# A change to a kernel

A Trainium2 kernel in raw Bass. Each change is traced through the code before it is run; then its result is given, and at the end why.

## The inputs

The reference program's inputs, by name, type and shape:

~~~text
L0_attn_x: float32 [4, 2048, 256]
L0_attn_Wq: float32 [256, 256]
L0_attn_Wk: float32 [256, 256]
L0_attn_Wv: float32 [256, 256]
L0_attn_Wb: float32 [16, 256]
L0_attn_Wo: float32 [256, 256]
L0_attn_conv_q: float32 [256, 4]
L0_attn_conv_k: float32 [256, 4]
L0_attn_conv_v: float32 [256, 4]
L0_attn_o_norm_w: float32 [16]
L0_ffn_gate_w: float32 [32, 256]
L0_ffn_gate_bias: float32 [32]
L0_ffn_expert_gate: float32 [32, 128, 256]
L0_ffn_expert_up: float32 [32, 128, 256]
L0_ffn_expert_down: float32 [32, 256, 128]
L0_ffn_shared_gate: float32 [256, 256]
L0_ffn_shared_up: float32 [256, 256]
L0_ffn_shared_down: float32 [256, 256]
L1_attn_A_log: float32 [16]
L1_attn_B: float32 [16, 256]
L1_attn_C: float32 [256, 16]
L1_attn_D: float32 [256]
L1_attn_W_delta: float32 [256, 256]
L1_attn_b_delta: float32 [256]
L1_ffn_weight: float32 [256, 256]
L1_ffn_bias: float32 [256]
~~~

## The kernel

This version passes the check below. Parts that the changes do not touch are left out, as marked.

~~~python
import concourse.bass as bass
from concourse import mybir
from contextlib import ExitStack
B, D, H, HD = 4, 256, 16, 16
P = 128
G = D // P
TB = 128
CH = 32
NC = TB // CH
N = B * TB
KC = 4
HIST = KC - 1
E, EG, TOPG, TOPK, SCALING = 32, 4, 2, 8, 2.5
EI = 128
SHARED = 2
NS = 16
QB = 32
TILE = 256
EW = 2 * G * EI + D
F32, I32 = mybir.dt.float32, mybir.dt.int32
ALU, ACT, AX = mybir.AluOpType, mybir.ActivationFunctionType, mybir.AxisListType
# ... lines 22 to 30 left out
        self.sem, self.n = sem, 0
    def did(self, instruction):
        instruction.then_inc(self.sem, 1)
        self.n += 1
    def wait(self, engine, back=0):
        engine.wait_ge(self.sem, self.n - back)
def stages(j, NB):
    on = {s: j + ahead for s, ahead in (("A", 2), ("B", 1), ("C", 0), ("P", -1)) if 0 <= j + ahead < NB}
    if "P" in on and (on["P"] + 1) % (NB // 2) == 0:
        on["H"] = on["P"] // (NB // 2)
    return on
def x_places(NB):
    places, used = {}, [0] * X_BANKS
    for j in range(-2, NB + 1):
        on = stages(j, NB)
        for stage, name in X_ORDER:
            if stage in on:
                bank = sum(used) % X_BANKS
# ... lines 49 to 57 stand in the diff
    HB = NB // HALVES
    CAP = B * T // HALVES + TILE
    NTH = B * T // HALVES * TOPK // TILE + E - 1
    NT = HALVES * NTH
    NQ = -(-NTH // P)
    ROWS = E * CAP + E * TILE
    xs = [nc.dram_tensor(f"scr_xs{h}", [ROWS, D], F32, kind="Internal").ap() for h in range(HALVES)]
    ys = nc.dram_tensor("scr_ys", [NT * TILE, D], F32, kind="Internal").ap()
    x1s = nc.dram_tensor("scr_x1", [NB, P, NC * D], F32, kind="Internal").ap()
    places, x_used = x_places(NB)
    with ExitStack() as ctx:
        first = ctx.enter_context(ExitStack())
        def sb(name, shape, dt=F32):
            return ctx.enter_context(nc.sbuf_tensor(name, shape, dt))
        def sb1(name, shape, dt=F32):
            return first.enter_context(nc.sbuf_tensor(name, shape, dt))
        def sem(name):
            return ctx.enter_context(nc.semaphore(name))
        identity = sb("identity", [P, P])
        w_quant = sb("w_quant", [P, G, D])
        one_col = sb("one_col", [P, 1])
        zero_col = sb("zero_col", [P, 1])
# ... lines 80 to 84 left out
        wsel = sb("wsel", [P, NB, NC, TOPK])
        idx = sb("idx", [P, 2, NC, TOPK], I32)
        idx_y = sb("idx_y", [P, NB, NC, TOPK], I32)
        pos8 = sb("pos8", [P, NB, NC, TOPK])
        steps_y = sb("steps_y", [P, HALVES, E])
        oh2 = sb("oh2", [P, NC, TOPK, E])
        sum2 = sb("sum2", [P, NC, TOPK])
        ones_all = sb("ones_all", [P, P])
        macc = sb("macc", [P, NC + 1, E])
        ecap1 = sb("ecap1", [P, E])
        tile_no = sb("tile_no", [P, NQ])
        tab = sb("tab", [P, HALVES, P], I32)
        ztab = sb("ztab", [P, HALVES, E], I32)
        cnt = sb("cnt", [P, E])
        cnt_i = sb("cnt_i", [P, E], I32)
        ntile = sb("ntile", [P, E])
        t_incl = sb("t_incl", [P, E])
        cmp_t = sb("cmp_t", [P, NQ, E])
        mul_t = sb("mul_t", [P, NQ, E])
        tab_f = sb("tab_f", [P, 2, 4])
        zeros = sb("zeros", [P, 2 * D])
        w_delta = sb("w_delta", [P, G, D])
        w_bs = sb("w_bs", [P, G, 2 * NS])
        w_cs = sb("w_cs", [P, D])
        d_diag = sb("d_diag", [P, G, P])
        bias_row = sb("bias_row", [1, D])
        ones_mean = sb("ones_mean", [P, 2 * NS])
        b_delta = sb("b_delta", [P, G])
        qs = sb("qs", [P, NC * D // QB, 3])
# ... lines 114 to 131 stand in the diff
        sq = sb1("sq", [P, 2 * G, N])
        xn = sq[:, 0:G, :].rearrange("p g (c d) -> p (g c) d", d=D)
        xT = sq[:, G:2 * G, :]
        raw = sb1("raw", [P, 3 * G, B, HIST + TB])
        conv = sb1("conv", [P, 3 * G, N])
        beta = sb1("beta", [P, G, N])
        nq = sb1("nq", [P, 2, 2, G, N])
        kne = sb1("kne", [P, 2, G, N])
        kt = sb1("kt", [P, 2, G, NC, B, 2 * HD])
        bv = sb1("bv", [P, 2, G, NC, B, 2 * HD])
        a_c = sb1("a_c", [P, CH, 2 * H])
        tu = sb1("tu", [P, 2, CH, CH])
        tmp = sb1("tmp", [P, 2 * 240])
        tt = sb1("tt", [P, 2, CH, 2 * H])
        pt = sb1("pt", [P, 2, NC, H, CH])
        r_sb = sb1("r_sb", [P, D])
        u_sb = sb1("u_sb", [P, D])
        s_sb = sb1("s_sb", [P, G, B, 2 * HD])
        o = sb1("o", [P, 2, G, NC, B, 2 * HD])
# ... lines 151 to 154 left out
        xT1 = sb1("xT1", [P, G, N])
        silu_s = sb1("silu_s", [P, N])
        h_s = sb1("h_s", [P, SHARED, N])
# ... lines 158 to 173 left out
        oh1 = sq_o[:].rearrange("p (c k e) -> p c k e", c=NC, k=TOPK)
# ... lines 175 to 177 left out
        wr = sb("wr", [P, NW, EW])
        xT2 = sb("xT2", [P, 2, G, TILE])
        sg2 = sb("sg2", [P, 2, TILE])
        h2 = sb("h2", [P, 2, TILE])
        y2 = sb("y2", [P, NY, 2, D])
        NG = 6
        yg = sb("yg", [P, NG, TOPK, D])
# ... lines 185 to 200 left out
        ps = ctx.enter_context(nc.psum_tensor("ps", [P, 8, 512], F32))
# ... lines 202 to 211 left out
        s_init = sem("s_init")
# ... lines 213 to 266 left out
        s_x3 = [sem(f"s_x3{n}") for n in range(3)]
        s_yg = [sem(f"s_yg{n}") for n in range(NG)]
        s_comb = sem("s_comb")
        s_3t = sem("s_3t")
        s_3te = sem("s_3te")
        s_dp = sem("s_dp")
        s_spi = sem("s_spi")
        s_sp = sem("s_sp")
        s_bx = sem("s_bx")
        s_da = sem("s_da")
        s_hs = sem("s_hs")
        s_y = sem("s_y")
        s_yadd = sem("s_yadd")
        s_qt = sem("s_qt")
        s_qte = sem("s_qte")
        s_q = sem("s_q")
        s_fin = sem("s_fin")
        s_store = sem("s_store")
        s_d3, s_dq = sem("s_d3"), sem("s_dq")
# ... lines 286 to 295 stand in the diff
        def filled(engine, name, i):
            bank, use = places[name, i]
            engine.wait_ge(s_xf[bank], use + 1)
            return bank
        def emptied(engine, name, i):
            bank, use = places[name, i]
            engine.wait_ge(s_xe[bank], use + 1)
        def quad(b):
            return slice(32 * b, 32 * b + 32)
        def by_quadrant(dram, sbuf):
            for b in range(B):
                yield dram[b].rearrange("(c t) d -> t c d", t=CH), sbuf[quad(b)]
        @block.sync
        def _(sp):
            for dst, src in constants:
                sp.dma_start(dst, src).then_inc(s_const, 16)
            def load_x(i):
                if i:
                    sp.wait_ge(s_xn["pre"], i)
# ... lines 315 to 328 left out
            for h in range(HALVES):
                for n in range(E):
                    sp.dma_start(xs[h][E * CAP + n * TILE:E * CAP + (n + 1) * TILE, :]
                                 .rearrange("(p r) d -> p (r d)", r=2), zeros[:]).then_inc(s_zero, 16)
            def clear_ends(h):
                sp.wait_ge(s_ztab, h + 1)
                for e in range(E):
                    at = sp.value_load(ztab[0:1, h, e:e + 1], min_val=0, max_val=ROWS - TILE)
                    sp.dma_start(xs[h][bass.ds(at, TILE), :].rearrange("(p r) d -> p (r d)", r=2), zeros[:])\
# ... lines 338 to 347 left out
            sp.wait_ge(s_tab, HALVES)
            sp.wait_ge(s_zero, 16 * 2 * HALVES * E)
            for n in range(2):
                sp.wait_ge(s_scat[n], 16 * NC * TOPK * NB // 2)
            for i in range(NT):
                h, n = i // NTH, i % NTH
                at = sp.value_load(tab[n // P:n // P + 1, h, n % P:n % P + 1], min_val=0, max_val=ROWS - TILE)
                if i >= NX:
                    sp.wait_ge(s_2t, i - NX + 1)
                sp.dma_start(xt[:, i % NX].rearrange("p r d -> p (r d)"),
                             xs[h][bass.ds(at, TILE), :].rearrange("(p r) d -> p (r d)", r=2))\
# ... lines 359 to 363 left out
                sp.dma_start(wr[:, i % NW, :], wexp[bass.ds(e, 1), :, :].rearrange("o p w -> p (o w)"))\
# ... lines 365 to 381 left out
        def _(pool):
            for i in range(NB):
                pool.wait_ge(s_idx, i + 1)
                for c in range(NC):
                    for k in range(TOPK):
# ... lines 387 to 389 left out
            for i in range(NT):
                pool.wait_ge(s_2ye, i + 1)
                pool.dma_start(ys[i * TILE:(i + 1) * TILE, :].rearrange("(p r) d -> p (r d)", r=2),
# ... lines 393 to 396 left out
            for i in range(NB):
                for c in range(NC):
# ... lines 399 to 401 left out
                    for k in range(TOPK):
# ... lines 403 to 406 left out
        def _(pe):
            pe.wait_ge(s_const, ALL_CONST)
            pe.wait_ge(s_ready, 1)
            for g in range(G):
                for n in range(G):
                    last = pe.transpose(ps[:, g, n * P:(n + 1) * P],
                                        qa0[:, n * D + g * P:n * D + (g + 1) * P], identity[:])
                last.then_inc(s_wqp, 1)
            pe.wait_ge(s_wq, 2)
            pe.matmul(ps[:, ST, 0:D], identity[:], zeros[:, 0:D], start=True, stop=True)
# ... lines 417 to 423 left out
            def turn_rows(name, i, src):
                for g in range(G):
                    bank = into(f"{name}{g}", i)
                    for c in range(NC):
                        last = pe.transpose(ps[:, bank, c * P:(c + 1) * P], src[:, c, g * P:(g + 1) * P],
                                            identity[:])
                    done(last, bank)
            def pairs(i, c):
# ... lines 432 to 434 left out
                for b in range(B):
                    for e in range(2):
                        for g in range(G):
                            at = slice(c * P + 32 * b, c * P + 32 * b + 32)
                            for q in range(4):
                                last = pe.matmul(ps[quad(q), AP + g, b * 128 + e * 64:b * 128 + e * 64 + 64],
                                                 kne[quad(q), e, g, at], nq[quad(q), i % 2, :, g, at],
                                                 start=True, stop=True)
                last.then_inc(s_ap, 1)
            def from_state(j, c):
# ... lines 445 to 450 left out
                for kind, bank in ((0, RU), (1, QP)):
                    for g in range(G):
                        for b in range(B):
# ... lines 454 to 460 left out
            def solved(j, c):
# ... lines 462 to 464 left out
                for u in range(H):
                    for q in range(4):
                        last = pe.matmul(ps[quad(q), RU, D + u * HD:D + (u + 1) * HD],
                                         tt[quad(q), c // 2, :, (c % 2) * H + u],
                                         r_sb[quad(q), u * HD:(u + 1) * HD], start=True, stop=True)
                last.then_inc(s_tr, 1)
            def to_state(j, c):
# ... lines 472 to 474 left out
                for g in range(G):
                    for b in range(B):
# ... lines 477 to 483 left out
                for u in range(H):
                    for q in range(4):
                        last = pe.matmul(ps[quad(q), QP, D + u * HD:D + (u + 1) * HD],
                                         pt[quad(q), j % 2, c, u, :],
                                         u_sb[quad(q), u * HD:(u + 1) * HD], start=True, stop=True)
# ... lines 489 to 500 left out
            def norms(i, *ns):
                for n in ns:
                    bank = into(f"NORM{n}", i)
                    pe.wait_ge(s_sq, 4 * i + n + 1)
                    done(pe.matmul(ps[:, bank, :], ones_head[:], sq[:, n, :], start=True, stop=True), bank)
            def attention(p):
                pe.wait_ge(s_oT, p + 1)
                for m in range(2):
                    bank = into(f"WO{m}", p)
                    for c in (2 * m, 2 * m + 1):
                        for k in range(G):
                            last = pe.matmul(ps[:, bank, (c % 2) * D:(c % 2 + 1) * D], oT[:, k, c * P:(c + 1) * P],
                                             w_o[:, k, :], start=k == 0, stop=k == G - 1)
                    done(last, bank)
            def logits(p):
                pe.wait_ge(s_xn["route"], p + 1)
                turn_rows("RT", p, xn_r[:, p % 2])
                bank = into("LG", p)
                emptied(pe, "RT0", p)
                emptied(pe, "RT1", p)
                for c in range(NC):
                    for k in range(G):
# ... lines 523 to 532 stand in the diff
                emptied(pe, "SU0", p)
                emptied(pe, "SU1", p)
                for m in range(2):
                    bank = into(f"SD{m}", p)
# ... lines 537 to 543 stand in the diff
                bank = into("RK", p)
                pe.matmul(ps[:, bank, 0:NC * E], before[:], took[:].rearrange("p c e -> p (c e)"),
                          start=True, stop=False)
                done(pe.matmul(ps[:, bank, 0:NC * E], ones_all[:], macc[:, 0:NC, :].rearrange("p c e -> p (c e)"),
                               start=False, stop=True), bank)
            def tables(h):
                bank = into("CN", h)
                done(pe.matmul(ps[:, bank, 0:E], ones_all[:], macc[:, NC, :], start=True, stop=True), bank)
                pe.wait_ge(s_tabf, h + 1)
                bank = into("TB", h)
                done(pe.transpose(ps[0:8, bank, 0:P], tab_f[:].rearrange("p w q -> p (w q)"), identity[:]), bank)
            for j in range(-2, NB + 1):
                on = stages(j, NB)
                a, b_, p = on.get("A"), on.get("B"), on.get("P")
                A, Bs, C, Ps = a is not None, b_ is not None, "C" in on, p is not None
                if C:
                    from_state(j, 0)
                if Bs:
# ... lines 562 to 577 left out
                if Ps:
                    attention(p)
                if C:
                    from_state(j, 1)
                if Bs:
                    pairs(b_, 3)
                if A:
                    project(a, 3, 4)
                if C:
                    solved(j, 1)
                if A:
                    project(a, 5)
                if C:
                    to_state(j, 1)
                if A:
                    project(a, 6, 7)
                if Ps:
                    logits(p)
# ... lines 596 to 608 stand in the diff
                    shared_down(p)
                if A:
                    norms(a, 0, 1)
                if C:
                    from_state(j, 3)
                if A:
                    norms(a, 2, 3)
                if C:
                    solved(j, 3)
                if Ps:
                    ranks(p)
                if C:
                    to_state(j, 3)
                if "H" in on:
                    tables(on["H"])
            for bank in range(2):
                pe.wait_ge(s_xe[bank], x_used[bank])
            def turn_tile(i):
# ... lines 627 to 629 left out
                for k in range(G):
                    for r in range(2):
                        last = pe.transpose(ps[:, i % 2, k * TILE + r * P:k * TILE + (r + 1) * P],
                                            xt[:, i % NX, r, k * P:(k + 1) * P], identity[:])
                last.then_inc(s_2t, 1)
            def up_tile(i):
# ... lines 636 to 639 left out
                for half in range(2):
                    for k in range(G):
                        at = half * G * EI + k * EI
                        last = pe.matmul(ps[:, 2 + i % 2, half * TILE:(half + 1) * TILE], wr[:, i % NW, at:at + EI],
                                         xT2[:, i % 2, k, :], start=k == 0, stop=k == G - 1)
                last.then_inc(s_2g, 1)
            def down_tile(i):
# ... lines 647 to 649 left out
                for r in range(2):
                    last = pe.matmul(ps[:, 4 + i % 2, r * D:(r + 1) * D], h2[:, i % 2, r * P:(r + 1) * P],
                                     wr[:, i % NW, 2 * G * EI:], start=True, stop=True)
                last.then_inc(s_2y, 1)
            pe.wait_ge(s_tab, HALVES)
# ... lines 655 to 663 left out
            def deltas(i):
# ... lines 665 to 667 left out
                for g in range(G):
                    if i:
                        pe.wait_ge(s_3te, 2 * (i - 1) + g + 1)
                    for c in range(NC):
                        last = pe.transpose(ps[:, g, c * P:(c + 1) * P], xa[:, c, g * P:(g + 1) * P], identity[:])
# ... lines 673 to 676 left out
                for g in range(G):
                    for k in range(G):
                        last = pe.matmul(ps[:, 2 + g, :], w_delta[:, k, g * P:(g + 1) * P], xT3[:, k, :],
# ... lines 680 to 683 left out
                for b in range(B):
                    for k in range(G):
                        pe.matmul(ps[quad(b), 4, TB:2 * TB], w_bs[:, k, :],
                                  xT3[:, k, :].rearrange("p (c b t) -> p b c t", c=NC, b=B)[:, b],
                                  start=k == 0, stop=k == G - 1)
            def mean_delta(i):
                pe.wait_ge(s_sp, 4 * (i + 1))
                for b in range(B):
                    for n in range(4):
                        last = pe.matmul(ps[quad(b), 4, 0:TB], ones_mean[:],
                                         sq3[:, n, :].rearrange("p (c b t) -> p b c t", c=NC, b=B)[:, b],
                                         start=n == 0, stop=n == 3)
                last.then_inc(s_bx, 1)
            def skips(i):
# ... lines 698 to 700 left out
                for m in range(2):
                    for c in (2 * m, 2 * m + 1):
                        for k in range(G):
                            at = (c % 2) * D + k * P
                            pe.matmul(ps[:, 5 + m, at:at + P], xT3[:, k, c * P:(c + 1) * P], d_diag[:, k, :],
                                      start=c % 2 == 0 and k == 0, stop=False, skip_group_check=True)
            def outputs(i):
                pe.wait_ge(s_hs, i + 1)
                for m in range(2):
                    for c in (2 * m, 2 * m + 1):
                        for b in range(B):
                            last = pe.matmul(ps[quad(b), 5 + m, (c % 2) * D:(c % 2 + 1) * D],
                                             hs[quad(b), c * CH:(c + 1) * CH], w_cs[quad(b), :],
                                             start=False, stop=True, skip_group_check=True)
                last.then_inc(s_y, 1)
            def quant(i):
                pe.wait_ge(s_xn["quant"], i + 1)
                for g in range(G):
                    bank = (7, 5)[g]
                    for c in range(NC):
                        last = pe.transpose(ps[:, bank, c * P:(c + 1) * P], xq[:, c, g * P:(g + 1) * P], identity[:])
                    last.then_inc(s_qt, 1)
                pe.wait_ge(s_qte, 2 * (i + 1))
                for m in range(2):
                    for c in (2 * m, 2 * m + 1):
# ... lines 726 to 728 left out
                        last = pe.matmul(ps[:, 6 + m, (c % 2) * D:(c % 2 + 1) * D], ones_all[0:1, :], bias_row[0:1, :],
# ... lines 730 to 741 left out
        def _(act):
# ... lines 743 to 745 left out
            def empty(name, i, dst, func=ACT.Copy, **more):
                bank = filled(act, name, i)
                src = ps[:, bank, :]
                if len(dst.shape) == 3:
                    src = src.rearrange("p (c d) -> p c d", c=dst.shape[1])
# ... lines 751 to 756 left out
            def key_halves(i):
# ... lines 758 to 760 left out
                for e in range(2):
                    nc.scalar.activation(kne[:, e], conv[:, G:2 * G, :], ACT.Copy, scale=par[:, e:e + 1])\
# ... lines 763 to 772 left out
            def raws(i, *ns):
                for n in ns:
# ... lines 775 to 779 left out
                    nc.scalar.activation(raw[:, n, :, HIST:].rearrange("p b (c t) -> p c b t", c=NC),
                                         ps[:, bank, :].rearrange("p (c b t) -> p c b t", c=NC, b=B), ACT.Copy)\
# ... lines 782 to 812 left out
            def inverses(p):
                act.wait_ge(s_ored, p + 1)
                nc.scalar.activation(o_rs[:], o_rs[:], ACT.Ln, bias=eps_col[:], scale=1.0 / HD).then_inc(s_oln, 1)
                act.wait_ge(s_oln, p + 1)
                nc.scalar.activation(o_rs[:], o_rs[:], ACT.Exp, scale=-0.5).then_inc(s_orn, 1)
            def halves(name, i, dst):
                for g in range(G):
                    empty(f"{name}{g}", i, dst[:, g, :])
# ... lines 821 to 824 left out
            def gate(p, n):
                if n:
                    emptied(act, f"SU{n - 1}", p)
                empty(f"SG{n}", p, silu_s[:], ACT.Silu)
            act.wait_ge(s_ready, 1)
            for j in range(-2, NB + 1):
                on = stages(j, NB)
                a, b_, p = on.get("A"), on.get("B"), on.get("P")
# ... lines 833 to 839 left out
                if A:
                    halves("XT", a, xT)
# ... lines 842 to 857 left out
                if Ps:
                    halves("RT", p, xT1)
# ... lines 860 to 872 left out
            for i in range(NT):
# ... lines 874 to 876 left out
                nc.scalar.activation(sg2[:, i % 2, :], ps[:, 2 + i % 2, 0:TILE], ACT.Silu).then_inc(s_2s, 1)
# ... lines 878 to 882 left out
            def delta(i):
# ... lines 884 to 888 left out
                for g in range(G):
# ... lines 890 to 892 left out
                    nc.scalar.activation(sq3[:, g, :], ps[:, 2 + g, :], ACT.Abs, bias=b_delta[:, g:g + 1])\
                        .then_inc(s_spi, 1)
                    nc.scalar.activation(sq3[:, 2 + g, :], ps[:, 2 + g, :], ACT.Relu, bias=b_delta[:, g:g + 1])\
# ... lines 896 to 920 left out
        def _(dve):
            V = nc.vector
            sA, sB, sP, sT, s3, sQ, sI = (Steps(s) for s in (s_dA, s_dB, s_dP, s_dT, s_d3, s_dq, s_init))
            def norm_stats(src, ph, st):
# ... lines 925 to 930 left out
                V.tensor_scalar(std[ph][:], mv[ph][:, :, 1], 1e-5, None, ALU.add).then_inc(s_var[ph], 1)
            def normalize(dst, src, ph, i, st):
# ... lines 933 to 935 left out
                for c in range(NC):
                    last = V.tensor_scalar(dst[:, c, :], src[:, c, :], mv[ph][:, c, 0:1],
                                           std[ph][:, c:c + 1], ALU.subtract, ALU.mult)
# ... lines 939 to 941 left out
            def quantize(qa, qb, qc, n, st):
# ... lines 943 to 948 left out
                st.did(V.tensor_reduce(qs[:, 0:n, 0], blk(qb), AX.X, ALU.max))
                st.wait(dve)
                st.did(V.tensor_scalar(qs[:, 0:n, 1], qs[:, 0:n, 0], 1.0 / 7.5, 1e-30, ALU.mult, ALU.max))
# ... lines 952 to 954 left out
                st.did(V.tensor_tensor(blk(qb), blk(qa), per_block(2), ALU.mult))
# ... lines 956 to 958 left out
                st.did(V.tensor_scalar(qc, qc, 1.0, STEP_MAGIC, ALU.max, ALU.mult))
                st.wait(dve)
                st.did(V.tensor_tensor(qa, qb, qc, ALU.add))
                st.wait(dve)
                st.did(V.tensor_tensor(qa, qa, qc, ALU.subtract))
                st.wait(dve)
                st.did(V.tensor_tensor(qb, qa, qb, ALU.subtract))
                st.wait(dve)
                st.did(V.scalar_tensor_tensor(qb, qb, 16 * STEP_MAGIC, qc, ALU.mult, ALU.is_equal))
                st.wait(dve)
                st.did(V.tensor_tensor(qb, qb, qc, ALU.mult))
                st.wait(dve)
                st.did(V.scalar_tensor_tensor(qa, qb, -1.0 / (8 * STEP_MAGIC), qa, ALU.mult, ALU.add))
                st.wait(dve)
                return V.tensor_tensor(blk(qa), blk(qa), per_block(1), ALU.mult)
            V.memset(zeros[:], 0.0).then_inc(s_init, 1)
            sI.n = 1
            sI.did(V.memset(raw[:, :, :, TB:TB + HIST], 0.0))
            sI.did(V.memset(eps_col[:], 1e-6))
            sI.did(V.memset(one_col[:], 1.0))
            sI.did(V.memset(zero_col[:], 0.0))
            sI.did(V.memset(ones_all[:], 1.0))
            sI.did(V.memset(least_col[:], 1e-12))
            sI.did(V.memset(less_col[:], -1e-12))
            sI.did(V.memset(macc[:], 0.0))
            sI.did(V.memset(tab_f[:], 0.0))
            V.memset(s_sb[:], 0.0).then_inc(s_sev, 1)
            dve.wait_ge(s_const, ALL_CONST)
            dve.wait_ge(s_aneg, 1)
# ... lines 988 to 993 stand in the diff
                dve.wait_ge(s_x, 64 * (i + 1))
                norm_stats(x_in, "pre", sA)
            def pre_rows(i):
                normalize(xn, x_in, "pre", i, sA).then_inc(s_xn["pre"], 1)
            def tap(i, n, k):
                if k == 0:
                    emptied(dve, f"PROJ{n}", i)
                else:
                    tapped[n]()
                dst = conv[:, n, :].rearrange("p (c b t) -> p c b t", c=NC, b=B)
                src = raw[:, n, :, k:k + TB].rearrange("p b (c t) -> p c b t", c=NC)
                for c in range(NC):
                    last = V.scalar_tensor_tensor(dst[:, c], src[:, c], conv_w[:, n // G, n % G, k:k + 1], dst[:, c],
                                                  ALU.mult, ALU.add)
                    if c < NC - 1:
                        sA.did(last)
                if k < HIST - 1:
                    sA.did(last)
                    at = sA.n
                    tapped[n] = lambda: dve.wait_ge(s_dA, at)
# ... lines 1014 to 1020 left out
            def products(i):
# ... lines 1022 to 1024 left out
                sA.did(V.scalar_tensor_tensor(nq[:, i % 2, 1], conv[:, 0:G, :], HD ** -0.5, sq[:, 0:G, :],
                                              ALU.mult, ALU.mult))
                V.tensor_tensor(conv[:, G:2 * G, :], conv[:, G:2 * G, :], sq[:, G:2 * G, :], ALU.mult)\
# ... lines 1028 to 1031 left out
                sA.did(V.scalar_tensor_tensor(nq[:, i % 2, 0], conv[:, G:2 * G, :], -1.0, beta[:], ALU.mult, ALU.mult))
                dve.wait_ge(s_silu, 6 * (i + 1))
                V.tensor_tensor(conv[:, 2 * G:3 * G, :], conv[:, 2 * G:3 * G, :], beta[:], ALU.mult)\
# ... lines 1035 to 1042 left out
            def pair_tiles(i, c):
# ... lines 1044 to 1048 left out
                got = ps[:, AP:AP + G, :].rearrange("p g (u k t) -> p (g u) k t", k=2, t=CH)
                sB.did(V.tensor_tensor(a_c[:, :, (c % 2) * H:(c % 2 + 1) * H].rearrange("p t u -> p u t"),
                                       got[:, :, 0, :], m_strict[:].unsqueeze(1).broadcast_to([P, H, CH]), ALU.mult))
                V.tensor_tensor(pt[:, i % 2, c], got[:, :, 1, :], m_incl[:].unsqueeze(1).broadcast_to([P, H, CH]),
                                ALU.mult).then_inc(s_apf, 1)
# ... lines 1054 to 1057 left out
            def solve_diagonal():
                sB.wait(dve)
                flat = tu[:].rearrange("p s i k -> p (s i k)").rearrange("p (s r) -> p s r", s=2)
                sT.did(V.memset(flat[:, :, 0:CH * CH:CH + 1], 1.0))
            def solve(j0, j1):
                for j in range(j0, j1):
                    rows = CH - 1 - j
                    part = tmp[:, 0:2 * rows * j].rearrange("p (s i k) -> p s i k", s=2, k=j)
                    sT.wait(dve)
                    sT.did(V.tensor_tensor(part, tu[:, :, j + 1:, j:j + 1].broadcast_to([P, 2, rows, j]),
                                           tu[:, :, j:j + 1, 0:j].broadcast_to([P, 2, rows, j]), ALU.mult))
                    sT.wait(dve)
                    sT.did(V.tensor_tensor(tu[:, :, j + 1:, 0:j], tu[:, :, j + 1:, 0:j], part, ALU.add))
# ... lines 1071 to 1077 left out
            def right_side(j, c):
# ... lines 1079 to 1081 left out
                V.tensor_tensor(r_sb[:].rearrange("p (g n) -> p g n", g=G),
                                ps[:, RU, 0:D].rearrange("p (g n) -> p g n", g=G),
                                bv[:, j % 2, :, c].rearrange("p g b m -> p g (b m)"), ALU.add).then_inc(s_rev, 1)
            def new_state(j, c):
# ... lines 1086 to 1088 left out
                V.tensor_tensor(s_sb[:].rearrange("p g b m -> p (g b) m"),
                                ps[:, ST, 0:D].rearrange("p (n m) -> p n m", m=2 * HD),
                                s_mask[:].unsqueeze(1).broadcast_to([P, G * B, 2 * HD]), ALU.mult).then_inc(s_sev, 1)
                dve.wait_ge(s_pu, n + 1)
                V.tensor_reduce(o[:, j % 2, :, c].rearrange("p g b m -> p g (b m)"),
                                ps[:, QP, :].rearrange("p (k g x) -> p g x k", k=2, g=G), AX.X, ALU.add)\
                    .then_inc(s_oev, 1)
            def head_sums(p):
                dve.wait_ge(s_osq, p + 1)
                V.tensor_reduce(o_rs[:], sq_o[:].rearrange("p (n d) -> p n d", d=HD), AX.X, ALU.add)\
                    .then_inc(s_ored, 1)
            def head_norm(p):
                dve.wait_ge(s_orn, p + 1)
                flat = o[:, p % 2].rearrange("p g c b m -> p (g c b m)")
                rows = flat.rearrange("p (n d) -> p n d", d=HD)
                V.tensor_tensor(rows, rows, o_rs[:].unsqueeze(2).broadcast_to([P, NC * H, HD]), ALU.mult)\
# ... lines 1105 to 1109 left out
            def residual(p):
                row = x_res[:].rearrange("p (m two) d -> p m (two d)", two=2)
                dve.wait_ge(s_xres, 64 * (p + 1))
                for m in range(2):
                    bank = filled(dve, f"WO{m}", p)
                    V.tensor_tensor(row[:, m], row[:, m], ps[:, bank, :], ALU.add).then_inc(s_xe[bank], 1)
# ... lines 1116 to 1118 left out
            def route_rows(p):
                if p >= 2:
                    dve.wait_ge(s_scat[p % 2], 16 * NC * TOPK * (p // 2))
                normalize(xn_r[:, p % 2], x_res, "route", p, sP).then_inc(s_xn["route"], 1)
            def choose(p):
                st = sP
                emptied(dve, "LG", p)
                st.did(V.tensor_tensor(choice[:], scores[:], gbias_row[:].unsqueeze(1).broadcast_to([P, NC, E]),
                                       ALU.add))
# ... lines 1128 to 1133 left out
                st.did(V.tensor_tensor(gsum[:], top_g[:, :, :, 0], top_g[:, :, :, 1], ALU.add))
# ... lines 1135 to 1140 left out
                st.did(V.tensor_tensor(cmp2[:], cmp2[:], lower_tri[:].unsqueeze(1).broadcast_to([P, NC, EG, EG]),
                                       ALU.mult))
                st.wait(dve)
                st.did(V.tensor_tensor(cmp1[:], cmp1[:], cmp2[:], ALU.add))
                st.wait(dve)
                st.did(V.tensor_reduce(gmask[:], cmp1[:], AX.X, ALU.add))
                st.wait(dve)
                st.did(V.tensor_scalar(gmask[:], gmask[:], float(TOPG), None, ALU.is_lt))
                st.wait(dve)
                grouped = choice[:].rearrange("p c (g s) -> p (c g) s", s=S)
                st.did(V.tensor_tensor(grouped, grouped, gmask[:].rearrange("p c g -> p (c g)").unsqueeze(2)
                                       .broadcast_to([P, NC * EG, S]), ALU.mult))
                st.wait(dve)
                st.did(V.tensor_scalar(choice[:], choice[:], 0.0, None, ALU.add))
# ... lines 1155 to 1165 left out
                for c in range(NC):
                    last = V.tensor_tensor(macc[:, c + 1, :], macc[:, c, :], took[:, c, :], ALU.add)
# ... lines 1168 to 1171 left out
                st.did(V.tensor_tensor(gw[:], took[:], scores[:], ALU.mult))
                st.wait(dve)
                st.did(V.tensor_reduce(wsum[:], gw[:], AX.X, ALU.add))
                st.wait(dve)
                st.did(V.tensor_scalar(wsum[:], wsum[:], 1e-20, None, ALU.add))
# ... lines 1177 to 1179 left out
                st.did(V.scalar_tensor_tensor(gw[:], gw[:], SCALING, wsum[:].unsqueeze(2).broadcast_to([P, NC, E]),
                                              ALU.mult, ALU.mult))
            def slots(p):
                st = sP
                bank = filled(dve, "RK", p)
                V.tensor_tensor(posv[:], ps[:, bank, 0:NC * E].rearrange("p (c e) -> p c e", c=NC),
                                ecap1[:].unsqueeze(1).broadcast_to([P, NC, E]), ALU.add).then_inc(s_xe[bank], 1)
                emptied(dve, "RK", p)
                st.did(V.tensor_tensor(posv[:], posv[:], took[:], ALU.mult))
# ... lines 1189 to 1192 left out
                st.did(V.tensor_scalar(idx[:, p % 2], pos8[:, p], -1.0, None, ALU.add))
                st.did(V.tensor_tensor(oh1, posv[:].unsqueeze(2).broadcast_to([P, NC, TOPK, E]),
                                       pos8[:, p].unsqueeze(3).broadcast_to([P, NC, TOPK, E]), ALU.is_equal))
                st.wait(dve)
                st.did(V.tensor_tensor(oh1, oh1, gw[:].unsqueeze(2).broadcast_to([P, NC, TOPK, E]), ALU.mult))
                st.wait(dve)
                V.tensor_reduce(wsel[:, p], oh1, AX.X, ALU.add).then_inc(s_idx, 1)
            def gated(p, n):
                emptied(dve, f"SG{n}", p)
                bank = filled(dve, f"SU{n}", p)
                V.tensor_tensor(h_s[:, n, :], silu_s[:], ps[:, bank, :], ALU.mult).then_inc(s_xe[bank], 1)
            def shared_rows(p):
                row = x_res[:].rearrange("p (m two) d -> p m (two d)", two=2)
                for m in range(2):
                    bank = filled(dve, f"SD{m}", p)
                    V.tensor_tensor(row[:, m], row[:, m], ps[:, bank, :], ALU.add).then_inc(s_xe[bank], 1)
# ... lines 1209 to 1211 left out
            def tables(h):
# ... lines 1213 to 1217 left out
                V.scalar_tensor_tensor(ztab[:, h], cnt[:], -1.0, ecap1[:], ALU.add, ALU.add).then_inc(s_ztab, 1)
                st.did(V.tensor_scalar(cnt_i[:], cnt[:], float(TILE - 1), None, ALU.add))
# ... lines 1220 to 1225 left out
                st.did(V.tensor_scalar(steps_y[:, h, 1:], ntile[:, 0:E - 1], float(TILE), -float(CAP),
                                       ALU.mult, ALU.add))
                st.did(V.tensor_tensor_scan(t_incl[:], ones_all[:, 0:E], ntile[:], zero_col[:], ALU.mult, ALU.add))
                st.wait(dve)
                upto = t_incl[:].unsqueeze(1).broadcast_to([P, NQ, E])
                st.did(V.tensor_tensor(cmp_t[:], upto, tile_no[:].unsqueeze(2).broadcast_to([P, NQ, E]), ALU.is_le))
                st.wait(dve)
                st.did(V.tensor_reduce(tab_f[:, 1, 0:NQ], cmp_t[:], AX.X, ALU.add))
                st.did(V.tensor_tensor(mul_t[:], cmp_t[:], upto, ALU.mult))
                st.wait(dve)
                st.did(V.tensor_reduce(tab_f[:, 0, 0:NQ], mul_t[:], AX.X, ALU.max))
                st.wait(dve)
                st.did(V.tensor_tensor(tab_f[:, 0, 0:NQ], tile_no[:], tab_f[:, 0, 0:NQ], ALU.subtract))
                st.wait(dve)
                st.did(V.tensor_scalar(tab_f[:, 0, 0:NQ], tab_f[:, 0, 0:NQ], float(TILE), None, ALU.mult))
                st.wait(dve)
                st.did(V.scalar_tensor_tensor(tab_f[:, 0, 0:NQ], tab_f[:, 1, 0:NQ], float(CAP), tab_f[:, 0, 0:NQ],
                                              ALU.mult, ALU.add))
                st.wait(dve)
                V.tensor_scalar(tab_f[:, 1, 0:NQ], tab_f[:, 1, 0:NQ], float(E - 1), None, ALU.min).then_inc(s_tabf, 1)
# ... lines 1246 to 1249 left out
            for j in range(-2, NB + 1):
                on = stages(j, NB)
                a, b_, p = on.get("A"), on.get("B"), on.get("P")
# ... lines 1253 to 1328 left out
            def rows_of_y(p):
                h = p // HB
                st = s3
                shape = [P, NC, TOPK, E]
                st.did(V.tensor_tensor(oh2[:], pos8[:, p].unsqueeze(3).broadcast_to(shape),
                                       ecap1[:].unsqueeze(1).unsqueeze(1).broadcast_to(shape), ALU.is_ge))
                st.wait(dve)
                st.did(V.tensor_tensor(oh2[:], oh2[:], steps_y[:, h].unsqueeze(1).unsqueeze(1).broadcast_to(shape),
                                       ALU.mult))
                st.wait(dve)
                st.did(V.tensor_reduce(sum2[:], oh2[:], AX.X, ALU.add))
                st.wait(dve)
                V.scalar_tensor_tensor(idx_y[:, p], sum2[:], float(h * NTH * TILE - 1), pos8[:, p], ALU.add, ALU.add)\
# ... lines 1342 to 1344 left out
            for i in range(NT):
# ... lines 1346 to 1350 left out
                V.tensor_tensor(h2[:, i % 2, :], sg2[:, i % 2, :], ps[:, 2 + i % 2, TILE:2 * TILE], ALU.mult)\
# ... lines 1352 to 1354 left out
            def combine(i, c):
                n = NC * i + c
                dve.wait_ge(s_yg[n % NG], 16 * TOPK * (n // NG + 1))
# ... lines 1358 to 1360 left out
                for k in range(TOPK):
                    if k:
                        s3.wait(dve)
                    last = V.scalar_tensor_tensor(row, yg[:, n % NG, k, :], wsel[:, i, c, k:k + 1], row,
                                                  ALU.mult, ALU.add)
                    if k < TOPK - 1:
# ... lines 1367 to 1375 left out
            def scan(i):
                dve.wait_ge(s_da, 2 * (i + 1))
                sQ.did(V.tensor_tensor(d_bx[:], d_all[:], ps[:, 4, TB:2 * TB], ALU.mult))
# ... lines 1379 to 1381 left out
                V.tensor_tensor_scan(hs[:], d_a[:], d_bx[:], h_last[:], ALU.mult, ALU.add).then_inc(s_hs, 1)
                dve.wait_ge(s_hs, i + 1)
                sQ.did(V.tensor_copy(h_last[:], hs[:, TB - 1:TB]))
            def add(i):
                row = x3[:, i % 3].rearrange("p (m two) d -> p m (two d)", two=2)
                dve.wait_ge(s_y, i + 1)
                for m in range(2):
                    sQ.did(V.tensor_tensor(row[:, m], row[:, m], ps[:, 5 + m, :], ALU.add))
# ... lines 1390 to 1398 left out
            def finish(i):
                row = x3[:, i % 3].rearrange("p (m two) d -> p m (two d)", two=2)
                dve.wait_ge(s_q, i + 1)
                for m in range(2):
                    last = V.tensor_tensor(row[:, m], row[:, m], ps[:, 6 + m, :], ALU.add)
# ... lines 1404 to 1406 left out
            for c in range(NC):
                combine(0, c)
            tail_means(0)
            tail_rows(0)
            for i in range(NB):
                scan(i)
                more = i + 1 < NB
                if more:
                    combine(i + 1, 0)
                    combine(i + 1, 1)
                add(i)
                if more:
                    combine(i + 1, 2)
                    combine(i + 1, 3)
                quant(i)
                if more:
                    tail_means(i + 1)
                    tail_rows(i + 1)
# ... lines 1425 to 1430 stand in the diff
    def halves(w):
        return np.ascontiguousarray(w.T.reshape(G, P, -1).transpose(1, 0, 2))
    def expert(gate, up, down):
# ... lines 1434 to 1450 stand in the diff
        "x": a["L0_attn_x"],
        "wproj": np.ascontiguousarray(np.stack([halves(w) for w in proj], 2)),
        "wo": halves(a["L0_attn_Wo"]),
# ... lines 1454 to 1472 stand in the diff
        "onorm": np.tile(a["L0_attn_o_norm_w"], P // HD)[:, None],
# ... lines 1474 to 1486 stand in the diff
           for n, v in arrays.items()}
    out = nc.dram_tensor("out", a["L0_attn_x"].shape, F32, kind="ExternalOutput").ap()
    network_kernel(nc, **aps, out=out)
    r = run_bass_kernel_spmd(nc, [{f"in_{n}": v for n, v in arrays.items()}], core_ids=[0])
    return r.results[0]["out"]
~~~

## The check

Each version is built for the chip and then run in the instruction-level simulator with its race detector on. The run must end, and the outputs must be finite and agree with the reference within bounds. A version can fail by a data race, a semaphore race, a deadlock, NaN or inf, wrong values, a read of memory that it has not written, or a refusal by the build. The simulator fills memory that was never written with NaN and refuses most reads of bytes that still belong to an earlier tile.

## Change 1, to the kernel above

~~~diff
--- before.py
+++ after.py
@@ -49,9 +49,8 @@
                 places[name, on[stage]] = bank, used[bank]
                 used[bank] += 1
     return places, used
-def network_kernel(nc, x, wproj, wo, wdelta, wb_state, wgate, wc_state, wsg, wsu, wsd, wexp, wquant,
-                   ident, heads, mean, ddiag, brow, gbrow, convw, onorm, alog, bdelta, lower,
-                   strict, incl, smask, parity, ltri, ecap, tiles, out):
+def network_kernel(nc, x, wproj, wo, wdelta, wb_state, wgate, wc_state, wshared, wexp, wquant, sel,
+                   ident, heads, mean, drow, brow, gbrow, convw, onorm, alog, bdelta, lower, out):
     T = x.shape[1]
     NB = T // TB
     HALVES = 2
@@ -114,18 +113,19 @@
         w_proj = sb1("w_proj", [P, G, 4, D])
         w_o = sb1("w_o", [P, G, D])
         w_gate = sb1("w_gate", [P, G, E])
-        w_sg = sb1("w_sg", [P, G, SHARED * EI])
-        w_su = sb1("w_su", [P, G, SHARED * EI])
-        w_sd = sb1("w_sd", [P, SHARED, D])
+        w_shared = sb1("w_shared", [P, SHARED, EW])
         ones_head = sb1("ones_head", [P, P])
         gbias_row = sb1("gbias_row", [P, E])
         conv_w = sb1("conv_w", [P, 3, G, KC])
         o_norm = sb1("o_norm", [P, 1])
         lower_tri = sb1("lower_tri", [P, EG, EG])
+        eye = sb1("eye", [P, CH])
+        caps = sb1("caps", [P, E])
         m_strict = sb1("m_strict", [P, CH])
         m_incl = sb1("m_incl", [P, CH])
         s_mask = sb1("s_mask", [P, 2 * HD])
         par = sb1("par", [P, 2])
+        upto = sb1("upto", [P, P])
         before = sb1("before", [P, P])
         x_in = sb1("x_in", [P, NC, D])
         x_res = sb1("x_res", [P, NC, D])
@@ -286,10 +286,11 @@
         constants = ((qa0.rearrange("p (o d) -> p o d", d=D), wquant), (identity[:], ident), (a_log[:], alog),
                      (o_norm[:], onorm), (w_proj[:], wproj), (conv_w[:], convw), (ones_head[:], heads),
                      (w_o[:], wo), (w_gate[:], wgate), (gbias_row[:], gbrow), (lower_tri[:], lower),
-                     (w_sg[:], wsg), (w_su[:], wsu), (w_sd[:], wsd), (m_strict[:], strict), (m_incl[:], incl),
-                     (s_mask[:], smask), (par[:], parity), (before[:], ltri), (ecap1[:], ecap),
-                     (tile_no[:], tiles), (w_delta[:], wdelta), (w_bs[:], wb_state), (w_cs[:], wc_state),
-                     (d_diag[:], ddiag), (bias_row[:], brow), (ones_mean[:], mean), (b_delta[:], bdelta))
+                     (w_shared[:], wshared), (w_delta[:], wdelta), (w_bs[:], wb_state),
+                     (d_diag[:].rearrange("p k d -> p (k d)"), drow), (bias_row[:], brow[0:1, :]),
+                     (ones_mean[:], mean), (b_delta[:], bdelta))
+        constants += tuple((w_cs[32 * b:32 * b + 32, :], wc_state[32 * b:32 * b + 32, b * D:(b + 1) * D])
+                           for b in range(B))
         ALL_CONST = 16 * len(constants)
         CHUNKS = NC * NB
         block = ctx.enter_context(nc.Block())
@@ -523,10 +524,11 @@
                         last = pe.matmul(ps[:, bank, c * E:(c + 1) * E], xT1[:, k, c * P:(c + 1) * P],
                                          w_gate[:, k, :], start=k == 0, stop=k == G - 1)
                 done(last, bank)
-            def shared_up(p, name, weights, n):
+            def shared_up(p, name, part, n):
                 bank = into(f"{name}{n}", p)
                 for k in range(G):
-                    last = pe.matmul(ps[:, bank, :], weights[:, k, n * EI:(n + 1) * EI], xT1[:, k, :],
+                    at = part * G * EI + k * EI
+                    last = pe.matmul(ps[:, bank, :], w_shared[:, n, at:at + EI], xT1[:, k, :],
                                      start=k == 0, stop=k == G - 1)
                 done(last, bank)
             def shared_down(p):
@@ -537,7 +539,7 @@
                     for c in (2 * m, 2 * m + 1):
                         for n in range(SHARED):
                             last = pe.matmul(ps[:, bank, (c % 2) * D:(c % 2 + 1) * D], h_s[:, n, c * P:(c + 1) * P],
-                                             w_sd[:, n, :], start=n == 0, stop=n == SHARED - 1)
+                                             w_shared[:, n, 2 * G * EI:], start=n == 0, stop=n == SHARED - 1)
                     done(last, bank)
             def ranks(p):
                 pe.wait_ge(s_took, p + 1)
@@ -596,13 +598,13 @@
                 if C:
                     from_state(j, 2)
                 if Ps:
-                    shared_up(p, "SG", w_sg, 0)
-                    shared_up(p, "SU", w_su, 0)
+                    shared_up(p, "SG", 0, 0)
+                    shared_up(p, "SU", 1, 0)
                 if C:
                     solved(j, 2)
                 if Ps:
-                    shared_up(p, "SG", w_sg, 1)
-                    shared_up(p, "SU", w_su, 1)
+                    shared_up(p, "SG", 0, 1)
+                    shared_up(p, "SU", 1, 1)
                 if C:
                     to_state(j, 2)
                 if Ps:
@@ -988,6 +990,24 @@
             sI.did(V.tensor_scalar(a_neg[:], a_neg[:], -1.0, None, ALU.mult))
             for g in range(G):
                 sI.did(V.tensor_scalar(w_o[:, g, :], w_o[:, g, :], o_norm[:], None, ALU.mult))
+                sI.did(V.tensor_tensor(d_diag[:, g, :], d_diag[:, g, :], identity[:], ALU.mult))
+            sI.did(V.tensor_reduce(eye[:], identity[:].rearrange("p (q t) -> p t q", t=CH), AX.X, ALU.add))
+            sI.did(V.tensor_reduce(s_mask[:], ones_head[:].rearrange("p (q t) -> p t q", t=2 * HD), AX.X, ALU.add))
+            sI.did(V.tensor_tensor_scan(upto[:], ones_all[:], identity[:], zero_col[:], ALU.mult, ALU.add))
+            sI.did(V.memset(caps[:], float(CAP)))
+            sI.wait(dve)
+            sI.did(V.tensor_tensor_scan(m_incl[:], ones_all[:, 0:CH], eye[:], zero_col[:], ALU.mult, ALU.add))
+            sI.did(V.tensor_copy(par[:], s_mask[:].rearrange("p (e m) -> p e m", e=2)[:, :, 0]))
+            sI.did(V.tensor_tensor(before[:], upto[:], identity[:], ALU.subtract))
+            sI.did(V.tensor_reduce(tile_no[:, 0:1], upto[:], AX.X, ALU.add))
+            sI.did(V.tensor_tensor_scan(ecap1[:], ones_all[:, 0:E], caps[:], zero_col[:], ALU.mult, ALU.add))
+            sI.wait(dve)
+            sI.did(V.tensor_tensor(m_strict[:], m_incl[:], eye[:], ALU.subtract))
+            sI.did(V.tensor_scalar(tile_no[:, 0:1], tile_no[:, 0:1], -1.0, float(P), ALU.mult, ALU.add))
+            sI.did(V.tensor_scalar(ecap1[:], ecap1[:], 1.0 - CAP, None, ALU.add))
+            sI.wait(dve)
+            for n in range(1, NQ):
+                sI.did(V.tensor_scalar(tile_no[:, n:n + 1], tile_no[:, 0:1], float(n * P), None, ALU.add))
             sI.wait(dve)
             quantize(qa0, qb0, qc0, G * D // QB, sI).then_inc(s_ready, 1)
             def pre_means(i):
@@ -1425,6 +1445,7 @@
                 finish(i)
 def kernel(**inputs):
     import numpy as np
+    import ml_dtypes
     import concourse.bacc as bacc
     from concourse.bass_utils import run_bass_kernel_spmd
     a = {k: np.asarray(v) for k, v in inputs.items()}
@@ -1434,17 +1455,11 @@
         return np.concatenate([halves(gate).reshape(P, -1), halves(up).reshape(P, -1), down.T], 1)
     proj = [a["L0_attn_Wq"], a["L0_attn_Wk"], a["L0_attn_Wv"], np.repeat(a["L0_attn_Wb"], HD, 0)]
     L1B = np.concatenate([a["L1_attn_B"]] * 2, 0)
-    ct = np.zeros((B, 32, D), np.float32)
-    ct[:, 0:NS] = a["L1_attn_C"].T
+    ct = np.zeros((B, 32, B, D), np.float32)
+    for b in range(B):
+        ct[b, 0:NS, b] = a["L1_attn_C"].T
+    sg, su, sd = a["L0_ffn_shared_gate"], a["L0_ffn_shared_up"], a["L0_ffn_shared_down"]
     eye = np.eye(P, dtype=np.float32)
-    T = a["L0_attn_x"].shape[1]
-    HALVES = 2
-    CAP = B * T // HALVES + TILE
-    NQ = -(-(B * T // HALVES * TOPK // TILE + E - 1) // P)
-    ddiag = np.zeros((P, G, P), np.float32)
-    ddiag[np.arange(P), :, np.arange(P)] = a["L1_attn_D"].reshape(G, P).T
-    at = np.arange(P)
-    step = np.arange(CH)
     def rows(v):
         return np.ascontiguousarray(np.broadcast_to(v, (P,) + v.shape))
     arrays = {
@@ -1454,19 +1469,21 @@
         "wdelta": halves(a["L1_attn_W_delta"]),
         "wb_state": halves(L1B),
         "wgate": halves(a["L0_ffn_gate_w"]),
-        "wc_state": ct.reshape(P, D),
-        "wsg": halves(a["L0_ffn_shared_gate"]),
-        "wsu": halves(a["L0_ffn_shared_up"]),
-        "wsd": np.ascontiguousarray(a["L0_ffn_shared_down"].T.reshape(SHARED, EI, D).transpose(1, 0, 2)),
+        "wc_state": ct.reshape(P, B * D),
+        "wshared": np.ascontiguousarray(np.stack(
+            [expert(sg[n * EI:(n + 1) * EI], su[n * EI:(n + 1) * EI], sd[:, n * EI:(n + 1) * EI])
+             for n in range(SHARED)], 1)),
         "wexp": np.ascontiguousarray(np.stack(
             [expert(a["L0_ffn_expert_gate"][e], a["L0_ffn_expert_up"][e], a["L0_ffn_expert_down"][e])
              for e in range(E)])),
         "wquant": np.ascontiguousarray(a["L1_ffn_weight"].reshape(G, P, D).transpose(1, 0, 2)),
+        "sel": np.ascontiguousarray(np.tile(np.repeat(np.eye(E), P, 1).reshape(E, E, P), (3, 1, 1))
+                                    .astype(ml_dtypes.bfloat16)),
         "ident": eye,
         "heads": np.kron(np.eye(P // HD), np.ones((HD, HD))).astype(np.float32),
         "mean": np.full((P, 2 * NS), 1.0 / D, np.float32),
-        "ddiag": ddiag,
-        "brow": a["L1_ffn_bias"][None],
+        "drow": rows(a["L1_attn_D"]),
+        "brow": rows(a["L1_ffn_bias"]),
         "gbrow": rows(a["L0_ffn_gate_bias"]),
         "convw": np.ascontiguousarray(np.stack(
             [a[f"L0_attn_conv_{n}"].reshape(G, P, KC) for n in "qkv"], 0).transpose(2, 0, 1, 3)),
@@ -1474,13 +1491,6 @@
         "alog": np.tile(a["L1_attn_A_log"], P // NS)[:, None],
         "bdelta": np.ascontiguousarray(a["L1_attn_b_delta"].reshape(G, P).T),
         "lower": rows(np.tril(np.ones((EG, EG), np.float32), -1)),
-        "strict": (step[None, :] > at[:, None] % CH).astype(np.float32),
-        "incl": (step[None, :] >= at[:, None] % CH).astype(np.float32),
-        "smask": (np.arange(2 * HD)[None, :] // HD == at[:, None] // HD % 2).astype(np.float32),
-        "parity": (np.arange(2)[None, :] == at[:, None] // HD % 2).astype(np.float32),
-        "ltri": (at[:, None] < at[None, :]).astype(np.float32),
-        "ecap": rows((np.arange(E) * CAP + 1).astype(np.float32)),
-        "tiles": (np.arange(NQ)[None, :] * P + at[:, None]).astype(np.float32),
     }
     nc = bacc.Bacc("TRN2", target_bir_lowering=False, num_devices=1)
     aps = {n: nc.dram_tensor(f"in_{n}", v.shape, mybir.dt.from_np(v.dtype), kind="ExternalInput").ap()
~~~

### Trace

1. The hunks, in order.
 - Signature: drops `wsg, wsu, wsd, ddiag, strict, incl, smask, parity, ltri, ecap, tiles` and gains `wshared, sel, drow`.
 - SBUF: `w_shared [P, 2, 768]` replaces `w_sg`, `w_su` and `w_sd`. New buffers are `eye [P,32]`, `caps [P,32]` and `upto [P,128]`.
 - Constants: one load of `w_shared`, a row load into `d_diag`, row 0 of `brow`, and four `w_cs` loads. Seven table loads are removed. `ALL_CONST` follows the tuple length.
 - PE: `shared_up` and `shared_down` index `w_shared`. The callers pass `part` 0 or 1.
 - DVE start-up: builds `d_diag`, `eye`, `s_mask`, `upto`, `caps`, `m_incl`, `par`, `before`, `tile_no`, `ecap1` and `m_strict` under `s_init`.
 - Host: new `ct`, `wshared`, `sel`, `drow` and `brow`. The old tables are dropped.

2. Signature and constants. Is every parameter supplied and every buffer loaded? The keys `wshared`, `sel`, `drow` and `brow` are all in `arrays`. `sel` is bf16 of shape (96, 32, 128) and no printed line reads it. Every load uses `s_const` with 16 each, and `ALL_CONST = 16 * len(constants)` is set after `constants += tuple(...)`, so the four `w_cs` loads are counted. `w_cs[32b:32b+32]` for b = 0..3 covers all 128 partitions. This closes at the `ALL_CONST` line.

3. `w_cs` values. `ct[b, 0:NS, b] = C.T` is reshaped to (128, 1024). For b = 2, rows 64..95 and columns 512..767 hold C.T in the first 16 rows and zeros in the other 16. That equals the former (B, 32, D) table.

4. `w_shared` layout. `expert` concatenates gate halves (256 columns), up halves (256) and `down.T` (256), giving 768 = `EW`. With part 1, k 1, `at = 256 + 128 = 384`, the second half of the up matrix, ending at 512. `2 * G * EI = 512` starts `down.T`. For n = 1, `sg[128:256]` matches the old slice `n * EI:(n + 1) * EI`, and `sd[:, 128:256]` transposed matches the old `reshape(SHARED, EI, D)` entry. Shapes are lhsT [128,128] and rhs [128,512], then rhs [128,256]. The bank and the start/stop flags are unchanged. Closed.

5. `d_diag`. The load puts the 256 entries of D in each row. Multiplying by `identity` leaves D[g*128 + p] on the diagonal, the former `ddiag`. The multiply follows `dve.wait_ge(s_const, ALL_CONST)`, so both operands have landed. Closed.

6. Derived masks. `identity` viewed as (q t) and summed over q gives `eye[p,t] = 1` where t = p mod 32. Row 37 of `ones_head` has ones in columns 32..47. Folded by 32 that gives t 0..15, and 37 // 16 % 2 = 0 agrees with the old `smask`. Columns 0 and 16 of it give `par`, shape [P,2]. The running sum of `identity` gives `upto[p,j] = 1` for j >= p. Minus `identity` it is j > p, the old `ltri`. The running sum of `eye` gives `incl`, and minus `eye` gives `strict`. All agree.

7. Counts. The row sum of `upto` is 128 - p, and times -1 plus 128 it is p. Later columns add 128 n. `ecap1` is the running sum CAP(e+1) plus 1 - CAP, that is e*CAP + 1. Both match the removed host tables.

8. Order among the new lines. `eye`, `s_mask`, `upto` and `caps` precede the first new `sI.wait(dve)`. `m_incl`, `par`, `before`, `tile_no` and the `ecap1` scan follow it. The next wait separates `m_strict` and the in-place adjustments, and the third separates the `tile_no[:, n]` copies. The final `sI.wait(dve)` precedes `quantize(...).then_inc(s_ready, 1)`. PE and ACT readers wait on `s_ready`, so consumers are ordered.

9. Do the first group's inputs have an order too? `d_diag`, `eye` and `s_mask` read only DMA-loaded bytes, covered by `s_const`. The scan `V.tensor_tensor_scan(upto[:], ones_all[:], identity[:], zero_col[:], ...)` also reads `ones_all` and `zero_col`. Their writers are `sI.did(V.memset(ones_all[:], 1.0))` and `sI.did(V.memset(zero_col[:], 0.0))` on the same engine.

10. Counting `s_init`: zeros 1, raw 2, eps_col 3, one_col 4, zero_col 5, ones_all 6, least_col 7, less_col 8, macc 9, tab_f 10. The scan would need a wait for at least 6. Between it and the memsets stand `dve.wait_ge(s_const, ALL_CONST)` and `dve.wait_ge(s_aneg, 1)`. The lines from `a_neg` to the scan add increments but no wait. The first `sI.wait(dve)` comes after the scan. Before the change, the `sI.wait(dve)` ahead of `quantize` preceded every printed read of these two buffers.

11. Could `s_const` or `s_aneg` carry that order? `s_const` counts DMAs of constants, none of which depends on the memsets. `s_aneg` comes from outside the printed DVE lines. The opening lines of the ACT body are left out, so whether its producer first waits on `s_init` is not shown. No printed line gives that edge.

12. Could queue order alone suffice? The Trainium skill's Vector engine page states that DRAIN is not a data-visibility fence and that a same-engine read after write needs a semaphore. It also reports that one intervening DVE instruction removed the stale read on the chip. Several stand here (`a_neg`, `w_o`, `d_diag`, `eye`, `s_mask`), so chip values would probably be right. That measurement is not an ordering edge for a race detector. This kernel waits even across intervening work, as `tapped[n] = lambda: dve.wait_ge(s_dA, at)` does. The suspicion stays open and becomes the finding: an unordered write and read of `ones_all` and `zero_col`.

13. Other scans. `m_incl` and `ecap1` also read `ones_all` and `zero_col`, but after the first new `sI.wait(dve)`, whose value exceeds 6. Only the `upto` scan is exposed.

14. Space and operand rules. The shared weights take 2048 * 3 = 6144 bytes before and 2 * 768 * 4 = 6144 after. Growth is 128 + 128 + 512 = 768 bytes per partition, which likely still fits. All new DVE operands start at partition 0, which avoids the quadrant hazard. The scan has the form already used for `t_incl`. The local `upto` in `tables` is a separate binding. Closed.

15. Weighing. Values, shapes, counts and consumer order agree. What remains is the `upto` scan, which reads `ones_all` and `zero_col` with no printed wait after their memsets. It occurs at start-up on every schedule unless the unseen ACT lines order it through `s_aneg`. The forecast is a data race reported at that scan, with the hidden producer of `s_aneg` as the main doubt.

Verdict before the run: it fails with a data race (chance of passing: 36 in 100).

### Result

The version failed with a data race.

~~~text
RaceCondition: Single-core race (core 0)
READ(ones_all) without proper synchronization with prior op WRITE(ones_all) which is DVE instruction #6, but this READ is only synchronized with DVE instructions through #0.
Prior Instruction I-46699 : DVE Memset out=[dt.float32@ones_all_set:[[128, 128], [1, 128]]] mode=Const constant=1065353216  update:S[s_init]++1
Current Instruction I-46714 : DVE TensorScalarPtr out=[dt.float32@upto_set:[[128, 128], [1, 128]]] in=[dt.float32@ones_all_set:[[128, 128], [1, 128]], dt.float32@zero_col_set:[[1, 128], [1, 1]], dt.float32@identity_set:[[128, 128], [1, 128]]] op0=AluOpType.mult reverse0=False op1=AluOpType.add reverse1=False apply_transpose=False is_tensor_scalar_addr=False is_scalar_tensor_tensor=True is_tensor_tensor_scan=True negate_second_output=False  update:S[s_init]++1
~~~

## Trying a fix

Steps 9 to 12 found it. I-46699 is the `ones_all` memset, step 10's sixth increment and the message's #6; I-46714 is the `upto` scan, synchronized only through #0. One `sI.wait(dve)` before the scan covers `ones_all` and `zero_col` together.

~~~diff
--- before.py
+++ after.py
@@ -994,4 +994,5 @@
             sI.did(V.tensor_reduce(eye[:], identity[:].rearrange("p (q t) -> p t q", t=CH), AX.X, ALU.add))
             sI.did(V.tensor_reduce(s_mask[:], ones_head[:].rearrange("p (q t) -> p t q", t=2 * HD), AX.X, ALU.add))
+            sI.wait(dve)
             sI.did(V.tensor_tensor_scan(upto[:], ones_all[:], identity[:], zero_col[:], ALU.mult, ALU.add))
             sI.did(V.memset(caps[:], float(CAP)))
~~~

The wait asks for every `s_init` increment made so far, the memsets of `ones_all` and `zero_col` among them. All come from earlier DVE instructions, so it cannot deadlock, and it changes no count or space. Later reads of derived buffers already follow waits. The remaining risk is a second fault hidden by the early stop, perhaps in left-out readers of the new tables; the values traced correctly, so a pass is likely. Chance of passing: 88 in 100.

The patched version passed the check.

The run confirms the cure: the race is gone and no second fault showed; the patched version was not run on a chip. The change stays whole. At the new wait `sI.n` is 17, while `dve.wait_ge(s_init, 6)` would cover both memsets. The scan thus also waits for later work it does not read, such as `eye` and `s_mask`.

## Why change 1 failed

The deciding rule is that program order on the Vector engine gives no read-after-write edge; the Vector engine page of the Trainium skill says that the flush after each instruction does not make such a read safe, and that a semaphore does. Before the change, the `sI.wait(dve)` ahead of `quantize` protected the printed readers.

On the chip the same page measured that one intervening DVE op removes the stale read. Twelve DVE operations stand between the `ones_all` memset and the scan, so likely only the checker objects; not run on a chip.

The trace in hindsight. The forecast was right, and by the right cause. Steps 9 and 10 decided it, and they hold: the count of `s_init` and the missing wait before the scan. Step 11 left the producer of `s_aneg` open, because the opening of the ACT body is left out. The failing run settles that doubt: `s_aneg` brought no edge. Step 12's view that chip values would probably be right remains untested. Step 13 took the `upto` scan to be the one exposed, and the patched version passed with a single wait ahead of that scan.

To carry over. For each new DVE read of bytes that an earlier DVE instruction wrote, a memset constant included, check that a wait stands before it whose count is reached only after that write, or an explicit drain between the two. A wait on the writer's own semaphore gives this, and so does one on a semaphore whose producer itself waited for the write. Here the waits on `s_const` and `s_aneg` gave no such edge, and program order on the queue did not count.
